# A change to a kernel

A Trainium2 kernel in raw Bass. Each change is traced through the code before it is run; then its result is given, and at the end why.

## The inputs

From the reference program:

~~~python
kernel_name = 'mk_adj_preln_d2_adj_r2_e2e5a5'
~~~

The reference program's inputs, by name, type and shape:

~~~text
x: float32 [32, 256, 128]
adj: float32 [256, 256]
L0_gnn_W1: float32 [128, 128]
L0_gnn_b1: float32 [128]
L0_gnn_W2: float32 [128, 128]
L0_gnn_b2: float32 [128]
L1_gnn_Wg0: float32 [128, 128]
L1_gnn_bg0: float32 [128]
L1_gnn_Wg1: float32 [128, 128]
L1_gnn_bg1: float32 [128]
L1_gnn_Wih: float32 [4, 512, 128]
L1_gnn_Whh: float32 [4, 512, 128]
L1_gnn_bih: float32 [4, 512]
L1_gnn_bhh: float32 [4, 512]
~~~

## The kernel

This version passes the check below. Parts that the changes do not touch are left out, as marked.

~~~python
from contextlib import ExitStack
import concourse.bass as bass
from concourse import mybir
F32 = mybir.dt.float32
BF16 = mybir.dt.bfloat16
ALU = mybir.AluOpType
ACT = mybir.ActivationFunctionType
AX = mybir.AxisListType
P = 128
TINY = 1e-30
E2_MIN = 1e-20
SEED = 1e-15
BIG = 1e15
MINOR_MIN = 1e-25
EPS = 1e-5
N_SKIP = 4
GATE = {"i": 0, "f": 1, "g": 2, "o": 3}
def gnn_kernel(nc, x, adj, W1, b1, W2, b2, Wg0, bg0, Wg1, bg1, Wih, Whh, bih, bhh, out):
    BATCH, N, D = x.shape
    NB = N // P
    K = N - 1
    WIDE_STEPS = P - 1
    CH = 16
    STEPS = N // 2
    ROWS = P // 2
    LANES = N // ROWS
    BLK = STEPS // 2
    NCH = BLK // CH
    WIDTH = (64, 128, 64)
    PTS = max(WIDTH)
    FINE = PTS // LANES
    SPAN = 4.0
    SWEEPS = len(WIDTH)
    CUTS = N // 16 - 1
    PAIRS = BATCH // 2
    GROUPS = BATCH // 4
    SLOTS = 4
    PHASE = {p: [(p, t, None) for t in range(p)] for p in range(2, N_SKIP + 1)}
    PHASE[1] = [(1, 0, 0), (1, 0, 1)]
    SETS = PAIRS // SLOTS
    UNITS = []
# ... lines 42 to 46 left out
    NU = len(UNITS)
    SUM_AT = (4, 70, 72, 138, 142)
    W3 = N // 3
    SIX = ((W3 + 1) // 2, W3 // 2)
    assert D == P and NB == 2
    with ExitStack() as ctx:
        def sb(name, shape, dt=F32):
            return ctx.enter_context(nc.sbuf_tensor(name, shape, dt))
        def sem(name):
            return ctx.enter_context(nc.semaphore(name))
        bank = [ctx.enter_context(nc.psum_tensor(f"bank{i}", [P, 512], F32)) for i in range(8)]
# ... lines 58 to 63 left out
        X = sb("X", [P, NB, BATCH, D])
        H = sb("H", [P, NB, BATCH, D])
        O = sb("O", [P, NB, BATCH, D])
# ... lines 67 to 70 left out
        Wl = sb("Wl", [P, 2, N_SKIP, 4, D])
        WlT = sb("WlT", [P, 2, N_SKIP, 4, D])
        adj_sb = sb("adj_sb", [P, NB, N]); adjT = sb("adjT", [P, NB, N])
        rowsum_T = sb("rowsum_T", [1, N])
# ... lines 75 to 77 left out
        A = sb("A", [P, NB, N]); V = sb("V", [P, NB, N]); tmp = sb("tmp", [P, NB, N])
# ... lines 79 to 81 left out
        NG = sb("NG", [P, N, 2]); RC = sb("RC", [P, N, 2]); sh = sb("sh", [P, N])
        junk2 = sb("junk2", [P, 2, N])
# ... lines 84 to 88 left out
        RT = sb("RT", [P, NB, N]); MT = sb("MT", [P, NB, N]); Rm = sb("Rm", [P, NB, N])
        o_rows = O[:].rearrange("p b a d -> p (b a d)").rearrange("p (r n) -> p r n", n=N)
        RVT, QT, Yn, IP = (o_rows[:, i:i + 2] for i in (24, 26, 28, 30))
        QTp = PmT
        dbc = sb("dbc", [P, N]); ne2 = sb("ne2", [P, N + 1])
# ... lines 94 to 100 left out
        R = o_rows[:, 18:22].rearrange("p r n -> p (r n)").rearrange("p (b k j) -> p b k j", b=NB, j=2)
# ... lines 102 to 109 left out
        dl4, q4, r4, gam, delta, aa, bb, zl, zr = (o_rows[:, i:j] for i, j in (
            (0, 4), (4, 8), (8, 12), (12, 14), (14, 16), (16, 18), (18, 20), (20, 22), (22, 24)))
        gmin = sb("gmin", [P, 2]); z = adj_sb; ssq = sb("ssq", [P, 2]); zn = sb("zn", [P, 2]); rn = sb("rn", [P, 2])
        nn4 = o_rows[:, 12:16]
        SEGS = 4 * (N // CH)
        uv = o_rows[:, 16:25].rearrange("p r n -> p (r n)")[:, 0:SEGS * 2 * (CH + 2)].rearrange("p (c e i) -> p c e i", e=2, i=CH + 2)
        vt_flat, pm_flat = (m[:].rearrange("p b n -> p (b n)") for m in (VT, Pm))
# ... lines 117 to 119 left out
        lead = pm_flat[:, 2 * SEGS:4 * SEGS].rearrange("p (q c e) -> p q c e", q=4, e=2)
        segm = pm_flat[:, 4 * SEGS:5 * SEGS]
        prod = sb("prod", [P, 4, 2, 2]); lmag = sb("lmag", [P, 4, 2]); lmax = sb("lmax", [P, 4])
        rec = o_rows[:, 26:31].rearrange("p r n -> p (r n)")[:, 0:4 * (N // CH) * (CH + 1)].rearrange("p (q c i) -> p q c i", q=4, i=CH + 1)
        nbs = drow
        Zk, U, UT = Gs, A, V
        cut = {n: sb(f"cut_{n}", [P, 2, CUTS]) for n in ("e", "sg", "t", "a", "b", "g", "ok", "st", "w")}
        b16 = sb("b16", [P, 2, 16]); b32 = sb("b32", [P, 2, 8]); b64 = sb("b64", [P, 2, 4]); b128 = sb("b128", [P, 2, 2])
        pick = sb("pick", [P, 2, 8]); sig = sb("sig", [P, 2]); s1 = sb("s1", [P, 2]); s2 = sb("s2", [P, 2])
        w_rows = Wl[:].rearrange("p i k g d -> p (i k g d)").rearrange("p (r n) -> p r n", n=512)
        aggs, hid = w_rows[:, 0:2], w_rows[:, 2:4]
        b2bc, bg1m = xjunk, sh; bg0m = sb("bg0m", [P, NB, D])
        bg1row = sb("bg1row", [1, D])
        third = Wl[:].rearrange("p i k g d -> p (i k g d)")[:, 0:2 * 3 * 2 * SLOTS * W3].rearrange("p (e t a w) -> p e t a w", e=2, t=3, a=2 * SLOTS)
        HT = O[:].rearrange("p b a d -> p (b a d)").rearrange("p (a n) -> p a n", n=N)
# ... lines 135 to 137 left out
        S = {n: sem(n) for n in """x_in adj_in w_in b_in lw_in consts dve_link colsum deg_rdy root0 diag_rdy drow_rdy lap_rdy
            lt_rdy adjT_rdy adjT_cp wlt_ps wlt_cp biases
            x_ready xrow_ready sig_ready root_ready g1_ready y_part y01_ready y0_ready y1_ready half_ready pb_ready p_ready c_ready
            xm_ready ym_ready vt_ready v_ready kc_ready ncp_ready sy_ready yb_ready t_ready s_ready prow_ready cx_ready gq_ready w_ready z_ready add0 add1 upd0 upd1 s_hist d0_ready seed_rdy half_upd
            ln_sum ln_mean ln_var ln_root ln_rstd ln_shift ln_norm
            wy_act wy_pool wy_pe poly_half sgn_ready chg_ready sweep_ps sweep_used ends_in corr_ready ring_ready ends_ps down_cp loc_in loc_ps sgn_carry
            z_norm z_root z_signed zt_ps zt_cp u_ps u_cp
            hT_ps hT_cp hw_ps hw_cp l0_agg l0_hids l1_y_ps l1_z_ps l0_o l0_os l0_y l0_x ln2_stats ln2_root ln2_norm ln2_relu
            l1_agg l1_aggs l1_y l1_ys l1_agg2 l1_agg2s l1_z l1_zs bgm_ps
            third_rdy gate_ps gate_act cell_rdy tanh_rdy h_rdy ig_rdy tr_ps out_add out_dma""".split()}
        block = ctx.enter_context(nc.Block())
        def ring_a(j):
            return (j - 1) % 16
        def ring_u(j):
            return 16 + (j - 1) % 16
        def ring_v(j):
            return 32 + (j + 1) % 4
        def halves(t):
            return t.rearrange("p (b n) -> p b n", b=NB)
        def window(c, p, t, part):
            if part is not None:
                return HT[:, 2 * c + part:2 * c + part + 1, :]
            if p == 2:
                return HT[:, 2 * c:2 * c + 2, t * P:(t + 1) * P]
            if p == 3:
                q = c % SLOTS
                return third[:, c // SLOTS % 2, t, 2 * q:2 * q + 2, :]
            o = (t % 2) * P
            return HT[:, 2 * c:2 * c + 2, o + t // 2:o + P:2]
        def sixth(rows, t, s):
            r, i = (3 * s + t) % 2, (3 * s + t) // 2
            return HT[:, rows, r * P + i:r * P + i + 3 * (SIX[s] - 1) + 1:3]
        def gate_at(p, q, i):
            n = 256 if p == 1 else 2 * (N // p)
            if p == 4:
                return bank[2 * q][:, n * i:n * (i + 1)]
            return bank[2 * q + i // 2][:, 256 * (i % 2):256 * (i % 2) + n]
# ... lines 175 to 199 left out
        def _(pool):
# ... lines 201 to 229 left out
            def begin_sweep():
                for row, rows, val in ((14, 1, 0.0), (15, 1, 1.0), (30, 1, 0.0), (31, 2, 1.0), (33, 1, 0.0)):
                    ins = g.memset(poly[:, row:row + rows], val)
                ins.then_inc(S["ring_ready"], 1)
# ... lines 234 to 266 left out
            def wy(i):
                act, me = S["wy_act"], S["wy_pool"]
                if i == 0:
                    pool.wait_ge(act, 1)
                    pool.wait_ge(S["v_ready"], K)
                    for b in range(NB):
                        ins = g.tensor_tensor(Vh[:, b], V[:, b], sc[:], ALU.mult)
                    ins.then_inc(me, 1)
                elif i == 1:
                    pool.wait_ge(act, 2)
                    g.affine_select(out=Pm[:], in_=Gs[:], compare_op=ALU.is_gt, fill=0.0, base=0,
                                    pattern=[[-P, NB], [1, N]], channel_multiplier=-1).then_inc(me, 1)
                elif i == 2:
                    pool.wait_ge(act, 4)
                    g.tensor_tensor(RT[:], ident[:], PmT[:], ALU.subtract).then_inc(me, 1)
                    g.tensor_tensor(MT[:], ident[:], PmT[:], ALU.add).then_inc(me, 1)
                elif i == 21:
                    pool.wait_ge(act, 30)
                    g.tensor_tensor(QTp[:].rearrange("p b (r i) -> p b i r", r=2), QT[:].rearrange("p b (i r) -> p b i r", r=2),
                                    ident[:].rearrange("p b (i r) -> p b i r", r=2), ALU.add).then_inc(me, 1)
            wy(0)
            pool.wait_ge(S["b_in"], 16 * 7)
            g.tensor_tensor(gate_b[:], gate_in[:, 0], gate_in[:, 1], ALU.add).then_inc(S["biases"], 1)
            for i in range(1, 22):
                wy(i)
                if i in (2 * NCH, 4 * NCH):
                    s = i // (2 * NCH)
                    pool.wait_ge(S["corr_ready"], s)
                    pool.wait_ge(S["sgn_ready"], 2 * NCH * s)
                    begin_sweep()
            for gr in range(SETS):
                pool.wait_ge(S["h_rdy"], UNITS.index((gr, (2, 1, None), SLOTS - 1)) + 1)
                rows = slice(2 * SLOTS * gr, 2 * SLOTS * (gr + 1))
                for t in range(3):
# ... lines 301 to 304 left out
        def _(act):
            a = nc.scalar.activation
            act.wait_ge(S["adjT_rdy"], 1)
            for j in range(NB):
                a(adjT[:, j].rearrange("p (r b i) -> p b i r", r=2, b=NB), bank[6][:, j * N:(j + 1) * N].rearrange("p (b i r) -> p b i r", b=NB, r=2),
                  ACT.Copy).then_inc(S["adjT_cp"], 1)
            act.wait_ge(S["deg_rdy"], 1)
            a(sq[:], deg[:], ACT.Sqrt).then_inc(S["root0"], 1)
            def norm1(k):
                for first, what in zip(SUM_AT, ("sum", "mean", "var", "root", "norm")):
# ... lines 315 to 351 left out
            def evac(dst, src, scale=1.0):
                a(dst[:], halves(bank[src][:]), ACT.Copy, scale=scale).then_inc(S["wy_act"], 1)
            def wy(i):
                if 1 <= i <= 21:
                    act.wait_ge(S["wy_pe"], i)
                if i == 1:
                    evac(Gs, 1); evac(VT, 2)
                elif i == 2:
                    evac(PmT, 1)
                elif 3 <= i <= 16:
                    if i % 2 == 1:
                        act.wait_ge(S["wy_pool"], 4)
                        evac(Pm, 1); evac(PmT, 2)
                    else:
                        evac(RT, 3)
                elif i == 17:
                    evac(Rm, 1, -1.0)
                elif i == 18:
                    evac(Yn, 2)
                elif i == 19:
                    evac(RT, 1)
                elif i == 20:
                    evac(RVT, 2)
                elif i == 21:
                    evac(QT, 1, -1.0)
            for s in range(SWEEPS):
                w = WIDTH[s]
                for n in range(2 * s * NCH, 2 * (s + 1) * NCH):
# ... lines 380 to 384 left out
                    if n % 2:
                        act.wait_ge(S["chg_ready"], n)
                        act.wait_ge(S["sgn_ready"], n + 1)
                        if n + 1 < 2 * (s + 1) * NCH:
                            a(sgn[:, :, 0, 0:w], sgn[:, :, CH, 0:w], ACT.Copy).then_inc(S["sgn_carry"], 1)
                        else:
                            a(sgn[:, :, 0], unit_row.unsqueeze(1).to_broadcast([P, 2, PTS]), ACT.Copy).then_inc(S["sgn_carry"], 1)
                    if 1 <= n <= 21:
                        wy(n)
                    if n % 2 == 0 and 2 <= n <= 16:
                        m = n // 2 - 1
                        act.wait_ge(S["wlt_ps"], m + 1)
                        a(WlT[:, m // 4, m % 4], bank[4 + m % 2][:].rearrange("p (g d) -> p g d", g=4), ACT.Copy).then_inc(S["wlt_cp"], 1)
                act.wait_ge(S["ends_ps"], 2 * s + 1)
                a(down[:, :, 0:w], bank[6][:, 0:2 * w].rearrange("p (i w) -> p i w", w=w), ACT.Copy).then_inc(S["down_cp"], 1)
            for c in range(PAIRS + 1):
                if c < PAIRS:
                    act.wait_ge(S["hT_ps"], c + 1)
                    if c >= 2:
                        act.wait_ge(S["hw_ps"], c - 1)
                    a(aggs[:, c % 2], bank[2 + c % 2][:], ACT.Copy).then_inc(S["hT_cp"], 1)
                if c >= 1:
                    e = c - 1
                    act.wait_ge(S["hw_ps"], e + 1)
                    a(H[:, :, 2 * e:2 * e + 2].rearrange("p b a d -> p a b d"), bank[4 + e % 2][:].rearrange("p (a b d) -> p a b d", a=2, b=NB),
                      ACT.Copy).then_inc(S["hw_cp"], 1)
            act.wait_ge(S["z_norm"], 1)
            a(zn[:], ssq[:], ACT.Sqrt).then_inc(S["z_root"], 1)
            act.wait_ge(S["zt_ps"], 1)
            a(Zk[:], halves(bank[1][:]), ACT.Copy).then_inc(S["zt_cp"], 1)
            act.wait_ge(S["u_ps"], 1)
            a(U[:], halves(bank[2][:]), ACT.Copy).then_inc(S["u_cp"], 1)
            act.wait_ge(S["u_ps"], 2)
            a(UT[:], halves(bank[3][:]), ACT.Copy).then_inc(S["u_cp"], 1)
            for c in range(PAIRS + 5):
                if c < PAIRS:
# ... lines 421 to 424 left out
                if c >= 4 and c % 2 == 0 and (c - 4) // 2 < GROUPS:
                    gr = (c - 4) // 2
                    act.wait_ge(S["ln2_stats"], gr + 1)
                    a(rstd2[:, :, 4 * gr:4 * gr + 4], mv2[:, :, 4 * gr:4 * gr + 4, 1], ACT.Sqrt).then_inc(S["ln2_root"], 1)
                if c >= 6 and c % 2 == 0:
                    gr = (c - 6) // 2
# ... lines 431 to 466 left out
            def mm256(dst, L, R, plus=()):
                for m in range(NB):
                    for b in range(NB):
                        last = mm(bank[dst][:, m * N:(m + 1) * N], L[:, b, m * P:(m + 1) * P], R[:, b, :], start=(b == 0), stop=(b == 1 and not plus))
                    for i, M in enumerate(plus):
                        last = mm(bank[dst][:, m * N:(m + 1) * N], idf, M[:, m, :], start=False, stop=(i + 1 == len(plus)))
                return last
            def tr256(dst, src):
                for b in range(NB):
                    for j in range(NB):
                        last = nc.tensor.transpose(bank[dst][:, j * N + b * P:j * N + (b + 1) * P], src[:, b, j * P:(j + 1) * P], idf)
                return last
# ... lines 479 to 526 left out
            def wy(i):
                act, pool, me = S["wy_act"], S["wy_pool"], S["wy_pe"]
                if i == 1:
                    pe.wait_ge(pool, 1)
                    mm256(1, Vh, Vh)
                    tr256(2, Vh).then_inc(me, 1)
                elif i == 2:
                    pe.wait_ge(act, 3)
                    pe.wait_ge(pool, 2)
                    tr256(1, Pm).then_inc(me, 1)
                elif i <= 16:
                    r = (i - 3) // 2
                    if i % 2 == 1:
                        pe.wait_ge(act, 4 + 3 * r)
                        mm256(1, PmT, Pm)
                        mm256(2, Pm, PmT).then_inc(me, 1)
                    else:
                        pe.wait_ge(act, 6 + 3 * r)
                        if r == 0:
                            pe.wait_ge(pool, 4)
                        mm256(3, Pm, RT, plus=(RT,)).then_inc(me, 1)
                elif i == 17:
                    pe.wait_ge(act, 25)
                    tr256(1, RT).then_inc(me, 1)
                elif i == 18:
                    pe.wait_ge(act, 26)
                    mm256(2, MT, Rm, plus=(ident, ident)).then_inc(me, 1)
                elif i == 19:
                    pe.wait_ge(act, 27)
                    mm256(1, Yn, RT).then_inc(me, 1)
                elif i == 20:
                    pe.wait_ge(act, 28)
                    mm256(2, RT, VT).then_inc(me, 1)
                elif i == 21:
                    pe.wait_ge(act, 29)
                    mm256(1, RVT, VT).then_inc(me, 1)
# ... lines 563 to 639 left out
            def aggregate(dst, c, M):
                for a_ in range(2):
                    for b in range(NB):
                        last = mm(bank[dst][:, a_ * N:(a_ + 1) * N], H[:, b, 2 * c + a_, :], M[:, b, :], start=(b == 0), stop=(b == 1))
                return last
# ... lines 645 to 696 left out
            def give_back(c, dst):
                for a_ in range(2):
                    for b in range(NB):
                        last = nc.tensor.transpose(bank[dst][:, (b * 2 + a_) * P:(b * 2 + a_ + 1) * P], HT[:, 2 * c + a_, b * P:(b + 1) * P], idf)
                last.then_inc(S["tr_ps"], 1)
# ... lines 702 to 731 left out
        def _(dve):
            v = nc.vector
            n_link = [0]
            def link(ins):
                n_link[0] += 1
                ins.then_inc(S["dve_link"], 1)
                dve.wait_ge(S["dve_link"], n_link[0])
            def mark(ins):
                n_link[0] += 1
                return ins.then_inc(S["dve_link"], 1)
# ... lines 742 to 857 left out
            link(ts(bnd[:, 2:3], bnd[:, 2:3], 1.0 / SPAN, None, ALU.mult))
            link(v.reciprocal(bnd[:, 7:8], bnd[:, 2:3]))
            link(ts(bnd[:, 3:4], bnd[:, 1:2], bnd[:, 7:8], -0.005 * SPAN, ALU.mult, ALU.add))
            step = 1.01 * SPAN / (ROWS * WIDTH[0])
            link(stt(out=bnd[:, 5:6], in0=bnd[:, 1:2], scalar=-1.0, in1=bnd[:, 0:1], op0=ALU.mult, op1=ALU.max))
            link(ts(bnd[:, 5:6], bnd[:, 5:6], bnd[:, 7:8], 8 * 2.0 ** -24, ALU.mult, ALU.mult))
            v.tensor_copy(dbh[0:ROWS], dbc[0:ROWS, 0:STEPS])
            v.tensor_copy(dbh[ROWS:P], dbc[ROWS:P, N - 1:N - 1 - STEPS:-1])
            v.tensor_copy(neh[0:ROWS], ne2[0:ROWS, 0:STEPS])
# ... lines 867 to 870 left out
            def changes(n, w):
                dve.wait_ge(S["sgn_ready"], n + 1)
                if n % 2 == 0 and n:
                    dve.wait_ge(S["sgn_carry"], n // 2)
                if n >= 2:
                    dve.wait_ge(S["sweep_ps"], n - 1)
                o = 8 * (n % 2)
                tt(chg[:, :, o:o + 8, 0:w], sgn[:, :, o + 1:o + 9, 0:w], sgn[:, :, o:o + 8, 0:w], ALU.mult).then_inc(S["chg_ready"], 1)
            def pair(j, w):
                return poly[:, ring_u(j):ring_v(j) + 1:ring_v(j) - ring_u(j), 0:w]
# ... lines 881 to 996 left out
            for o in range(2):
                rows = slice(o * ROWS, (o + 1) * ROWS)
                ins = ts(lamj[rows, :], lo[rows, o:LANES:2], 0.5 * step, bnd[rows, 2:3], ALU.add, ALU.mult)
            link(ins)
            inv = bnd[:, 7:8]
            for j in range(2):
                ts(dl4[:, j], dbc[:], lamj[:, j:j + 1], inv, ALU.subtract, ALU.mult)
                ts(dl4[:, 2 + j], dbc[:, ::-1], lamj[:, j:j + 1], inv, ALU.subtract, ALU.mult)
            link(ts(nbs[:], NG[:, :, 0], inv, -1.0, ALU.mult, ALU.mult))
            for j in range(2):
                ts(nn4[:, j], ne2[:, 0:N], inv, inv, ALU.mult, ALU.mult)
                ts(nn4[:, 2 + j], ne2[:, N:0:-1], inv, inv, ALU.mult, ALU.mult)
            dve.wait_ge(S["wy_pe"], 21)
            for e in range(2):
                v.memset(uv[:, :, e, 0], float(e))
                ins = v.memset(uv[:, :, e, 1], float(1 - e))
            link(ins)
            dseg, nseg = (m.rearrange("p q (c i) -> p (q c) i", i=CH) for m in (dl4, nn4))
            def wide(m, i):
                return m[:, :, i:i + 1].to_broadcast([P, SEGS, 2])
            tt(term1[:, 0], wide(nseg, 0), uv[:, :, :, 0], ALU.mult)
            for i in range(CH):
                mark(tt(term0, wide(dseg, i), uv[:, :, :, i + 1], ALU.mult))
                if i + 1 < CH:
                    tt(term1[:, (i + 1) % 2], wide(nseg, i + 1), uv[:, :, :, i + 1], ALU.mult)
                dve.wait_ge(S["dve_link"], n_link[0])
                link(tt(uv[:, :, :, i + 2], term0, term1[:, i % 2], ALU.add))
            for e in range(2):
# ... lines 1025 to 1032 left out
            link(v.memset(lead[:, :, 0, 0], 1.0))
            hop = seg.rearrange("p (q c) o e -> p q c o e", q=4)
            for c in range(N // CH - 1):
                link(tt(prod[:], hop[:, :, c], lead[:, :, c].unsqueeze(2).to_broadcast([P, 4, 2, 2]), ALU.mult))
                link(tt(lead[:, :, c + 1], prod[:, :, :, 0], prod[:, :, :, 1], ALU.add))
                if c % 4 == 3:
                    at_ = lead[:, :, c + 1]
                    link(stt(out=lmag[:], in0=at_, scalar=-1.0, in1=at_, op0=ALU.mult, op1=ALU.max))
                    link(v.tensor_reduce(lmax[:], lmag[:], AX.X, ALU.max))
                    link(ts(lmax[:], lmax[:], TINY, None, ALU.max))
                    link(v.reciprocal(lmax[:], lmax[:]))
                    link(tt(at_, at_, lmax[:].unsqueeze(2).to_broadcast([P, 4, 2]), ALU.mult))
            first = lead.rearrange("p q c e -> p (q c) e")
            for e in range(2):
                ins = tt(uv[:, :, e, 1:CH + 2], uv[:, :, e, 1:CH + 2], first[:, :, e:e + 1].to_broadcast([P, SEGS, CH + 1]), ALU.mult)
# ... lines 1048 to 1055 left out
            q_, r_ = (m.rearrange("p q (c i) -> p q c i", i=CH) for m in (q4, r4))
            tt(q_, pp[:, :, :, 2:CH + 2], rec[:, :, :, 0:CH], ALU.mult)
            link(tt(r_, pp[:, :, :, 1:CH + 1], rec[:, :, :, 1:CH + 1], ALU.mult))
            ts(q4, q4, BIG, -BIG, ALU.min, ALU.max)
            link(ts(r4, r4, BIG, -BIG, ALU.min, ALU.max))
            qb, rb = q4[:, 2:4, ::-1], r4[:, 2:4, ::-1]
            link(tt(gam[:], q4[:, 0:2], dl4[:, 0:2], ALU.subtract))
            link(tt(gam[:], gam[:], qb, ALU.add))
            link(tt(gam[:], gam[:], gam[:], ALU.mult))
            link(v.tensor_reduce(gmin[:], gam[:], AX.X, ALU.min))
            for j in range(2):
                link(ts(delta[:, j], gam[:, j], gmin[:, j:j + 1], None, ALU.is_le))
                link(v.tensor_tensor_scan(junk2[:, j], ones[:, 0:1].to_broadcast([P, N]), delta[:, j], 0.0, ALU.mult, ALU.add))
                link(stt(out=delta[:, j], in0=junk2[:, j], scalar=1.0, in1=delta[:, j], op0=ALU.is_le, op1=ALU.mult))
            nbb = nbs[:].unsqueeze(1).to_broadcast([P, 2, N])
            tt(aa[:], r4[:, 0:2], nbb, ALU.mult)
            v.memset(bb[:, :, 0:1], 0.0)
# ... lines 1073 to 1075 left out
                link(v.tensor_tensor_scan(zl[:, j, ::-1], aa[:, j, ::-1], delta[:, j, ::-1], 0.0, ALU.mult, ALU.add))
            link(tt(z[:], zr[:], zl[:], ALU.add))
            link(tt(z[:], z[:], delta[:], ALU.subtract))
            for j in range(2):
                ins = v.tensor_tensor_reduce(out=junk2[:, j], in0=z[:, j], in1=z[:, j], scale=1.0, scalar=0.0, op0=ALU.mult, op1=ALU.add, accum_out=ssq[:, j:j + 1])
            ins.then_inc(S["z_norm"], 1)
            dve.wait_ge(S["bgm_ps"], 1)
            v.tensor_copy(b2bc[:], bank[6][:, 0:D])
            v.tensor_copy(rowsum_T[:], bank[6][0:1, N:2 * N]).then_inc(S["biases"], 1)
            dve.wait_ge(S["bgm_ps"], 2)
            v.tensor_copy(bg0m[:], bank[5][:, 0:N].rearrange("p (b d) -> p b d", b=NB))
            v.tensor_copy(bg1m[:], bank[5][:, N:2 * N]).then_inc(S["biases"], 1)
            dve.wait_ge(S["z_root"], 1)
            link(v.reciprocal(rn[:], zn[:]))
            for j in range(2):
                link(ts(z[:, j], z[:, j], rn[:, j:j + 1], None, ALU.mult))
            e_, sg_, t_, a_, b_, g_, ok_, st_, w_ = (cut[n_][:] for n_ in ("e", "sg", "t", "a", "b", "g", "ok", "st", "w"))
            at = slice(15, 255, 16)
            nbc = nbs[:, at].unsqueeze(1).to_broadcast([P, 2, CUTS])
            link(ts(e_, off[:, at].unsqueeze(1).to_broadcast([P, 2, CUTS]), inv, None, ALU.mult))
            link(ts(sg_, nbc, 0.0, 2.0, ALU.is_ge, ALU.mult))
            link(ts(sg_, sg_, -1.0, None, ALU.add))
            link(tt(t_, sg_, z[:, :, 16:256:16], ALU.mult))
            link(tt(t_, t_, z[:, :, at], ALU.subtract))
            link(tt(a_, q4[:, 0:2, at], e_, ALU.subtract))
            link(tt(b_, q4[:, 2:4, 15:240:16][:, :, ::-1], e_, ALU.subtract))
            link(v.reciprocal(g_, a_))
            link(ts(g_, g_, BIG, -BIG, ALU.min, ALU.max))
            link(v.reciprocal(w_, b_))
            link(ts(w_, w_, BIG, -BIG, ALU.min, ALU.max))
            link(tt(g_, g_, w_, ALU.add))
            link(tt(g_, g_, e_, ALU.mult))
            link(ts(g_, g_, 1.0, None, ALU.add))
            link(stt(out=g_, in0=g_, scalar=-1.0, in1=g_, op0=ALU.mult, op1=ALU.max))
            link(ts(g_, g_, 1.0, None, ALU.max))
            link(tt(w_, t_, e_, ALU.mult))
            link(stt(out=w_, in0=w_, scalar=-1.0, in1=w_, op0=ALU.mult, op1=ALU.max))
            link(stt(out=w_, in0=w_, scalar=2.0 ** 0.5, in1=g_, op0=ALU.mult, op1=ALU.mult))
            link(ts(ok_, w_, bnd[:, 5:6], None, ALU.is_gt))
            link(ts(st_, t_, 0.0, 2.0, ALU.is_gt, ALU.mult))
            link(ts(st_, st_, -1.0, None, ALU.add))
            link(tt(ok_, ok_, st_, ALU.mult))
            link(v.tensor_reduce(b16[:], delta[:].rearrange("p s (g w) -> p s g w", w=16), AX.X, ALU.add))
            link(v.tensor_reduce(b32[:], b16[:].rearrange("p s (g w) -> p s g w", w=2), AX.X, ALU.add))
            link(v.tensor_reduce(b64[:], b32[:].rearrange("p s (g w) -> p s g w", w=2), AX.X, ALU.add))
            link(v.tensor_reduce(b128[:], b64[:].rearrange("p s (g w) -> p s g w", w=2), AX.X, ALU.add))
            link(v.tensor_copy(sig[:], ok_[:, :, 7]))
            for where, val, n_ in ((b128, ok_[:, :, 3:15:8], 2), (b64, ok_[:, :, 1:15:4], 4), (b32, st_[:, :, 0:15:2], 8)):
                link(tt(pick[:, :, 0:n_], where[:], val, ALU.mult))
                link(v.tensor_reduce(s1[:], pick[:, :, 0:n_], AX.X, ALU.add))
                link(tt(s2[:], sig[:], sig[:], ALU.mult))
                link(ts(s2[:], s2[:], -1.0, 1.0, ALU.mult, ALU.add))
                link(tt(s1[:], s1[:], s2[:], ALU.mult))
                link(tt(sig[:], sig[:], s1[:], ALU.add))
            for j in range(2):
                ins = ts(z[:, j], z[:, j], sig[:, j:j + 1], None, ALU.mult)
            ins.then_inc(S["z_signed"], 1)
            def norm2(gr):
                dve.wait_ge(S["ln2_root"], gr + 1)
                link(v.reciprocal(stats2[:, :, 4 * gr:4 * gr + 4, 0], rstd2[:, :, 4 * gr:4 * gr + 4]))
                for i in range(4 * gr, 4 * gr + 4):
                    for b in range(NB):
                        ins = ts(H[:, b, i], X[:, b, i], mv2[:, b, i, 0:1], stats2[:, b, i, 0:1], ALU.subtract, ALU.mult)
                    if i % 2:
                        ins.then_inc(S["ln2_norm"], 1)
            for c in range(1, PAIRS + 2):
                if c <= PAIRS:
                    e = c - 1
                    dve.wait_ge(S["l0_o"], e + 1)
                    tt(O[:, :, 2 * e:2 * e + 2, :], bank[4 + e % 2][:].rearrange("p (a b d) -> p b a d", a=2, b=NB),
                       b2bc[:].unsqueeze(1).unsqueeze(1).to_broadcast([P, NB, 2, D]), ALU.add).then_inc(S["l0_os"], 1)
                if c >= 3 and c % 2:
                    gr = (c - 3) // 2
# ... lines 1149 to 1191 left out
            def residual(c, src):
                dve.wait_ge(S["tr_ps"], c + 1)
                xs = X[:, :, 2 * c:2 * c + 2, :]
                tt(xs, xs, bank[src][:].rearrange("p (b a d) -> p b a d", a=2, b=NB), ALU.add).then_inc(S["out_add"], 1)
# ... lines 1196 to 1216 left out
_INS = ['x', 'adj', 'L0_gnn_W1', 'L0_gnn_b1', 'L0_gnn_W2', 'L0_gnn_b2', 'L1_gnn_Wg0', 'L1_gnn_bg0', 'L1_gnn_Wg1', 'L1_gnn_bg1',
        'L1_gnn_Wih', 'L1_gnn_Whh', 'L1_gnn_bih', 'L1_gnn_bhh']
def kernel(**inputs):
# ... lines 1220 to 1224 left out
    for name in _INS:
        a = np.ascontiguousarray(inputs[name])
        arrays[f"in_{name}"] = a
        args.append(nc.dram_tensor(f"in_{name}", a.shape, mybir.dt.from_np(a.dtype), kind="ExternalInput").ap())
    args.append(nc.dram_tensor("out_0", inputs["x"].shape, F32, kind="ExternalOutput").ap())
# ... lines 1230 to 1233 left out
~~~

## The check

Each version is built for the chip and then run in the instruction-level simulator with its race detector on. The run must end, and the outputs must be finite and agree with the reference within bounds. A version can fail by a data race, a semaphore race, a deadlock, NaN or inf, wrong values, a read of memory that it has not written, or a refusal by the build. The simulator fills memory that was never written with NaN and refuses most reads of bytes that still belong to an earlier tile.

## Change 1, to the kernel above

~~~diff
--- before.py
+++ after.py
@@ -110,7 +110,7 @@
         dl4, q4, r4, gam, delta, aa, bb, zl, zr = (o_rows[:, i:j] for i, j in (
             (0, 4), (4, 8), (8, 12), (12, 14), (14, 16), (16, 18), (18, 20), (20, 22), (22, 24)))
         gmin = sb("gmin", [P, 2]); z = adj_sb; ssq = sb("ssq", [P, 2]); zn = sb("zn", [P, 2]); rn = sb("rn", [P, 2])
-        nn4 = o_rows[:, 12:16]
+        nn4 = Wl[:].rearrange("p i k g d -> p (i k g d)")[:, 2048:2048 + 4 * N].rearrange("p (q n) -> p q n", q=4)
         SEGS = 4 * (N // CH)
         uv = o_rows[:, 16:25].rearrange("p r n -> p (r n)")[:, 0:SEGS * 2 * (CH + 2)].rearrange("p (c e i) -> p c e i", e=2, i=CH + 2)
         vt_flat, pm_flat = (m[:].rearrange("p b n -> p (b n)") for m in (VT, Pm))
@@ -123,9 +123,10 @@
         rec = o_rows[:, 26:31].rearrange("p r n -> p (r n)")[:, 0:4 * (N // CH) * (CH + 1)].rearrange("p (q c i) -> p q c i", q=4, i=CH + 1)
         nbs = drow
         Zk, U, UT = Gs, A, V
-        cut = {n: sb(f"cut_{n}", [P, 2, CUTS]) for n in ("e", "sg", "t", "a", "b", "g", "ok", "st", "w")}
-        b16 = sb("b16", [P, 2, 16]); b32 = sb("b32", [P, 2, 8]); b64 = sb("b64", [P, 2, 4]); b128 = sb("b128", [P, 2, 2])
-        pick = sb("pick", [P, 2, 8]); sig = sb("sig", [P, 2]); s1 = sb("s1", [P, 2]); s2 = sb("s2", [P, 2])
+        cut = {n: sb(f"cut_{n}", [P, 2, CUTS]) for n in ("t", "u", "ok", "st", "g", "h")}
+        fix = {n: sb(f"fix_{n}", [P, CUTS]) for n in ("e", "sg", "thr", "er")}
+        cab = sb("cab", [P, 2, 2, CUTS]); steps = sb("steps", [P, 2, CUTS + 2]); wh = sb("wh", [P, 2, CUTS])
+        sig = sb("sig", [P, 2]); s1 = sb("s1", [P, 2])
         w_rows = Wl[:].rearrange("p i k g d -> p (i k g d)").rearrange("p (r n) -> p r n", n=512)
         aggs, hid = w_rows[:, 0:2], w_rows[:, 2:4]
         b2bc, bg1m = xjunk, sh; bg0m = sb("bg0m", [P, NB, D])
@@ -141,7 +142,7 @@
             xm_ready ym_ready vt_ready v_ready kc_ready ncp_ready sy_ready yb_ready t_ready s_ready prow_ready cx_ready gq_ready w_ready z_ready add0 add1 upd0 upd1 s_hist d0_ready seed_rdy half_upd
             ln_sum ln_mean ln_var ln_root ln_rstd ln_shift ln_norm
             wy_act wy_pool wy_pe poly_half sgn_ready chg_ready sweep_ps sweep_used ends_in corr_ready ring_ready ends_ps down_cp loc_in loc_ps sgn_carry
-            z_norm z_root z_signed zt_ps zt_cp u_ps u_cp
+            pre_ready lo_ready uv_ready cut_pre q_ready cut_ab cut_rec cut_g pick_ready cut_wh z_norm z_root z_signed zt_ps zt_cp u_ps u_cp
             hT_ps hT_cp hw_ps hw_cp l0_agg l0_hids l1_y_ps l1_z_ps l0_o l0_os l0_y l0_x ln2_stats ln2_root ln2_norm ln2_relu
             l1_agg l1_aggs l1_y l1_ys l1_agg2 l1_agg2s l1_z l1_zs bgm_ps
             third_rdy gate_ps gate_act cell_rdy tanh_rdy h_rdy ig_rdy tr_ps out_add out_dma""".split()}
@@ -294,6 +295,53 @@
                     pool.wait_ge(S["corr_ready"], s)
                     pool.wait_ge(S["sgn_ready"], 2 * NCH * s)
                     begin_sweep()
+            tt = g.tensor_tensor
+            pool.wait_ge(S["pre_ready"], 1)
+            at = slice(15, 255, 16)
+            inv_ = bnd[:, 7:8].to_broadcast([P, CUTS])
+            tt(fix["e"][:], off[:, at], inv_, ALU.mult).then_inc(S["cut_pre"], 1)
+            g.tensor_scalar(fix["sg"][:], NG[:, at, 0], 0.0, 2.0, ALU.is_le, ALU.mult).then_inc(S["cut_pre"], 1)
+            g.memset(fix["thr"][:], -1.0).then_inc(S["cut_pre"], 1)
+            g.memset(steps[:, :, 0:1], 0.0)
+            g.memset(wh[:, :, 7:8], 8.0).then_inc(S["cut_pre"], 1)
+            pool.wait_ge(S["cut_pre"], 4)
+            g.tensor_scalar(fix["sg"][:], fix["sg"][:], -1.0, None, ALU.add).then_inc(S["cut_pre"], 1)
+            g.tensor_scalar(fix["thr"][:, 1:CUTS:2], bnd[:, 5:6].to_broadcast([P, CUTS // 2]), 2.0, None, ALU.mult).then_inc(S["cut_pre"], 1)
+            g.tensor_scalar(fix["er"][:], fix["e"][:], 2.0 ** 0.5, None, ALU.mult).then_inc(S["cut_pre"], 1)
+            pool.wait_ge(S["lo_ready"], 1)
+            for e in range(2):
+                g.memset(uv[:, :, e, 0], float(e))
+                ins = g.memset(uv[:, :, e, 1], float(1 - e))
+            ins.then_inc(S["uv_ready"], 1)
+            pool.wait_ge(S["q_ready"], 1)
+            pool.wait_ge(S["cut_pre"], 7)
+            e2 = fix["e"][:].unsqueeze(1).to_broadcast([P, 2, CUTS])
+            tt(cab[:, 0], q4[:, 0:2, at], e2, ALU.subtract)
+            tt(cab[:, 1], q4[:, 2:4, 15:240:16][:, :, ::-1], e2, ALU.subtract).then_inc(S["cut_ab"], 1)
+            pool.wait_ge(S["cut_rec"], 1)
+            g.tensor_scalar(cab[:], cab[:], BIG, -BIG, ALU.min, ALU.max).then_inc(S["cut_g"], 1)
+            pool.wait_ge(S["cut_g"], 1)
+            tt(cut["g"][:], cab[:, 0], cab[:, 1], ALU.add).then_inc(S["cut_g"], 1)
+            pool.wait_ge(S["cut_g"], 2)
+            tt(cut["g"][:], cut["g"][:], e2, ALU.mult).then_inc(S["cut_g"], 1)
+            pool.wait_ge(S["cut_g"], 3)
+            g.tensor_scalar(cut["h"][:], cut["g"][:], -1.0, -1.0, ALU.mult, ALU.add).then_inc(S["cut_g"], 1)
+            g.tensor_scalar(cut["g"][:], cut["g"][:], 1.0, 1.0, ALU.add, ALU.max).then_inc(S["cut_g"], 1)
+            pool.wait_ge(S["cut_g"], 5)
+            g.tensor_scalar(cut["h"][:], cut["h"][:], 1.0, None, ALU.max).then_inc(S["cut_g"], 1)
+            pool.wait_ge(S["cut_g"], 6)
+            tt(cut["g"][:], cut["g"][:], cut["h"][:], ALU.mult).then_inc(S["cut_g"], 1)
+            pool.wait_ge(S["cut_g"], 7)
+            tt(cut["g"][:], cut["g"][:], fix["er"][:].unsqueeze(1).to_broadcast([P, 2, CUTS]), ALU.mult).then_inc(S["cut_g"], 1)
+            pool.wait_ge(S["pick_ready"], 1)
+            g.tensor_scalar(steps[:, :, 1:CUTS + 2], junk2[:, :, 15:256:16], 1.0, None, ALU.min).then_inc(S["cut_wh"], 1)
+            pool.wait_ge(S["cut_wh"], 1)
+            tt(wh[:, :, 0:15:2], steps[:, :, 2:17:2], steps[:, :, 0:15:2], ALU.subtract).then_inc(S["cut_wh"], 1)
+            tt(wh[:, :, 1:15:4], steps[:, :, 4:17:4], steps[:, :, 0:13:4], ALU.subtract).then_inc(S["cut_wh"], 1)
+            tt(wh[:, :, 3:15:8], steps[:, :, 8:17:8], steps[:, :, 0:9:8], ALU.subtract).then_inc(S["cut_wh"], 1)
+            pool.wait_ge(S["cut_wh"], 4)
+            g.tensor_scalar(wh[:, :, 1:15:4], wh[:, :, 1:15:4], 2.0, None, ALU.mult)
+            g.tensor_scalar(wh[:, :, 3:15:8], wh[:, :, 3:15:8], 4.0, None, ALU.mult).then_inc(S["cut_wh"], 1)
             for gr in range(SETS):
                 pool.wait_ge(S["h_rdy"], UNITS.index((gr, (2, 1, None), SLOTS - 1)) + 1)
                 rows = slice(2 * SLOTS * gr, 2 * SLOTS * (gr + 1))
@@ -391,6 +439,12 @@
                             a(sgn[:, :, 0], unit_row.unsqueeze(1).to_broadcast([P, 2, PTS]), ACT.Copy).then_inc(S["sgn_carry"], 1)
                     if 1 <= n <= 21:
                         wy(n)
+                    if n == 20:
+                        act.wait_ge(S["pre_ready"], 1)
+                        act.wait_ge(S["wlt_ps"], 8)
+                        a(nn4[:, 0:2], ne2[:, 0:N].unsqueeze(1).to_broadcast([P, 2, N]), ACT.Copy, scale=bnd[:, 4:5])
+                        a(nn4[:, 2:4], ne2[:, N:0:-1].unsqueeze(1).to_broadcast([P, 2, N]), ACT.Copy, scale=bnd[:, 4:5])
+                        a(nbs[:], NG[:, :, 0], ACT.Copy, scale=bnd[:, 6:7]).then_inc(S["pre_ready"], 1)
                     if n % 2 == 0 and 2 <= n <= 16:
                         m = n // 2 - 1
                         act.wait_ge(S["wlt_ps"], m + 1)
@@ -408,8 +462,14 @@
                     act.wait_ge(S["hw_ps"], e + 1)
                     a(H[:, :, 2 * e:2 * e + 2].rearrange("p b a d -> p a b d"), bank[4 + e % 2][:].rearrange("p (a b d) -> p a b d", a=2, b=NB),
                       ACT.Copy).then_inc(S["hw_cp"], 1)
+            act.wait_ge(S["bgm_ps"], 1)
+            a(b2bc[:], bank[6][:, 0:D], ACT.Copy)
+            a(rowsum_T[:], bank[6][0:1, N:2 * N], ACT.Copy).then_inc(S["biases"], 1)
+            act.wait_ge(S["bgm_ps"], 2)
+            a(bg0m[:], bank[5][:, 0:N].rearrange("p (b d) -> p b d", b=NB), ACT.Copy)
+            a(bg1m[:], bank[5][:, N:2 * N], ACT.Copy).then_inc(S["biases"], 1)
             act.wait_ge(S["z_norm"], 1)
-            a(zn[:], ssq[:], ACT.Sqrt).then_inc(S["z_root"], 1)
+            a(zn[:], ssq[:], ACT.Sqrt, scale=0.25).then_inc(S["z_root"], 1)
             act.wait_ge(S["zt_ps"], 1)
             a(Zk[:], halves(bank[1][:]), ACT.Copy).then_inc(S["zt_cp"], 1)
             act.wait_ge(S["u_ps"], 1)
@@ -858,9 +918,11 @@
             link(ts(bnd[:, 2:3], bnd[:, 2:3], 1.0 / SPAN, None, ALU.mult))
             link(v.reciprocal(bnd[:, 7:8], bnd[:, 2:3]))
             link(ts(bnd[:, 3:4], bnd[:, 1:2], bnd[:, 7:8], -0.005 * SPAN, ALU.mult, ALU.add))
+            tt(bnd[:, 4:5], bnd[:, 7:8], bnd[:, 7:8], ALU.mult)
+            ts(bnd[:, 6:7], bnd[:, 7:8], -1.0, None, ALU.mult)
             step = 1.01 * SPAN / (ROWS * WIDTH[0])
             link(stt(out=bnd[:, 5:6], in0=bnd[:, 1:2], scalar=-1.0, in1=bnd[:, 0:1], op0=ALU.mult, op1=ALU.max))
-            link(ts(bnd[:, 5:6], bnd[:, 5:6], bnd[:, 7:8], 8 * 2.0 ** -24, ALU.mult, ALU.mult))
+            ts(bnd[:, 5:6], bnd[:, 5:6], bnd[:, 7:8], 8 * 2.0 ** -24, ALU.mult, ALU.mult).then_inc(S["pre_ready"], 1)
             v.tensor_copy(dbh[0:ROWS], dbc[0:ROWS, 0:STEPS])
             v.tensor_copy(dbh[ROWS:P], dbc[ROWS:P, N - 1:N - 1 - STEPS:-1])
             v.tensor_copy(neh[0:ROWS], ne2[0:ROWS, 0:STEPS])
@@ -997,20 +1059,15 @@
             for o in range(2):
                 rows = slice(o * ROWS, (o + 1) * ROWS)
                 ins = ts(lamj[rows, :], lo[rows, o:LANES:2], 0.5 * step, bnd[rows, 2:3], ALU.add, ALU.mult)
-            link(ins)
+            ins.then_inc(S["lo_ready"], 1)
+            dve.wait_ge(S["lo_ready"], 1)
             inv = bnd[:, 7:8]
             for j in range(2):
                 ts(dl4[:, j], dbc[:], lamj[:, j:j + 1], inv, ALU.subtract, ALU.mult)
                 ts(dl4[:, 2 + j], dbc[:, ::-1], lamj[:, j:j + 1], inv, ALU.subtract, ALU.mult)
-            link(ts(nbs[:], NG[:, :, 0], inv, -1.0, ALU.mult, ALU.mult))
-            for j in range(2):
-                ts(nn4[:, j], ne2[:, 0:N], inv, inv, ALU.mult, ALU.mult)
-                ts(nn4[:, 2 + j], ne2[:, N:0:-1], inv, inv, ALU.mult, ALU.mult)
-            dve.wait_ge(S["wy_pe"], 21)
-            for e in range(2):
-                v.memset(uv[:, :, e, 0], float(e))
-                ins = v.memset(uv[:, :, e, 1], float(1 - e))
-            link(ins)
+            dve.wait_ge(S["pre_ready"], 2)
+            dve.wait_ge(S["uv_ready"], 1)
+            dve.wait_ge(S["dve_link"], n_link[0])
             dseg, nseg = (m.rearrange("p q (c i) -> p (q c) i", i=CH) for m in (dl4, nn4))
             def wide(m, i):
                 return m[:, :, i:i + 1].to_broadcast([P, SEGS, 2])
@@ -1033,15 +1090,28 @@
             link(v.memset(lead[:, :, 0, 0], 1.0))
             hop = seg.rearrange("p (q c) o e -> p q c o e", q=4)
             for c in range(N // CH - 1):
-                link(tt(prod[:], hop[:, :, c], lead[:, :, c].unsqueeze(2).to_broadcast([P, 4, 2, 2]), ALU.mult))
-                link(tt(lead[:, :, c + 1], prod[:, :, :, 0], prod[:, :, :, 1], ALU.add))
-                if c % 4 == 3:
-                    at_ = lead[:, :, c + 1]
-                    link(stt(out=lmag[:], in0=at_, scalar=-1.0, in1=at_, op0=ALU.mult, op1=ALU.max))
-                    link(v.tensor_reduce(lmax[:], lmag[:], AX.X, ALU.max))
-                    link(ts(lmax[:], lmax[:], TINY, None, ALU.max))
-                    link(v.reciprocal(lmax[:], lmax[:]))
-                    link(tt(at_, at_, lmax[:].unsqueeze(2).to_broadcast([P, 4, 2]), ALU.mult))
+                m = c % 3
+                mark(tt(prod[:], hop[:, :, c], lead[:, :, c].unsqueeze(2).to_broadcast([P, 4, 2, 2]), ALU.mult))
+                n_prod = n_link[0]
+                if m == 2 and c < 13:
+                    mark(v.tensor_reduce(lmax[:], lead[:, :, c], AX.X, ALU.max, apply_absolute_value=True))
+                    n_scale = n_link[0]
+                if m == 0 and 3 <= c < 13:
+                    dve.wait_ge(S["dve_link"], n_scale)
+                    mark(v.reciprocal(lmax[:], lmax[:]))
+                    n_scale = n_link[0]
+                dve.wait_ge(S["dve_link"], n_prod)
+                mark(tt(lead[:, :, c + 1], prod[:, :, :, 0], prod[:, :, :, 1], ALU.add))
+                n_lead = n_link[0]
+                if m == 2 and c < 13:
+                    dve.wait_ge(S["dve_link"], n_scale)
+                    mark(ts(lmax[:], lmax[:], TINY, None, ALU.max))
+                    n_scale = n_link[0]
+                if m == 0 and 3 <= c < 13:
+                    dve.wait_ge(S["dve_link"], n_scale)
+                    mark(tt(hop[:, :, c + 1], hop[:, :, c + 1], lmax[:].unsqueeze(2).unsqueeze(3).to_broadcast([P, 4, 2, 2]), ALU.mult))
+                    n_lead = n_link[0]
+                dve.wait_ge(S["dve_link"], n_lead)
             first = lead.rearrange("p q c e -> p (q c) e")
             for e in range(2):
                 ins = tt(uv[:, :, e, 1:CH + 2], uv[:, :, e, 1:CH + 2], first[:, :, e:e + 1].to_broadcast([P, SEGS, CH + 1]), ALU.mult)
@@ -1056,17 +1126,27 @@
             q_, r_ = (m.rearrange("p q (c i) -> p q c i", i=CH) for m in (q4, r4))
             tt(q_, pp[:, :, :, 2:CH + 2], rec[:, :, :, 0:CH], ALU.mult)
             link(tt(r_, pp[:, :, :, 1:CH + 1], rec[:, :, :, 1:CH + 1], ALU.mult))
-            ts(q4, q4, BIG, -BIG, ALU.min, ALU.max)
+            ts(q4, q4, BIG, -BIG, ALU.min, ALU.max).then_inc(S["q_ready"], 1)
             link(ts(r4, r4, BIG, -BIG, ALU.min, ALU.max))
             qb, rb = q4[:, 2:4, ::-1], r4[:, 2:4, ::-1]
             link(tt(gam[:], q4[:, 0:2], dl4[:, 0:2], ALU.subtract))
             link(tt(gam[:], gam[:], qb, ALU.add))
             link(tt(gam[:], gam[:], gam[:], ALU.mult))
-            link(v.tensor_reduce(gmin[:], gam[:], AX.X, ALU.min))
+            mark(v.tensor_reduce(gmin[:], gam[:], AX.X, ALU.min))
+            n_min = n_link[0]
+            dve.wait_ge(S["cut_ab"], 1)
+            v.reciprocal(cab[:], cab[:]).then_inc(S["cut_rec"], 1)
+            dve.wait_ge(S["dve_link"], n_min)
             for j in range(2):
-                link(ts(delta[:, j], gam[:, j], gmin[:, j:j + 1], None, ALU.is_le))
-                link(v.tensor_tensor_scan(junk2[:, j], ones[:, 0:1].to_broadcast([P, N]), delta[:, j], 0.0, ALU.mult, ALU.add))
-                link(stt(out=delta[:, j], in0=junk2[:, j], scalar=1.0, in1=delta[:, j], op0=ALU.is_le, op1=ALU.mult))
+                mark(ts(delta[:, j], gam[:, j], gmin[:, j:j + 1], None, ALU.is_le))
+            for j in range(2):
+                dve.wait_ge(S["dve_link"], n_min + 1 + j)
+                ins = v.tensor_tensor_scan(junk2[:, j], ones[:, 0:1].to_broadcast([P, N]), delta[:, j], 0.0, ALU.mult, ALU.add)
+            ins.then_inc(S["pick_ready"], 1)
+            dve.wait_ge(S["pick_ready"], 1)
+            for j in range(2):
+                ins = stt(out=delta[:, j], in0=junk2[:, j], scalar=1.0, in1=delta[:, j], op0=ALU.is_le, op1=ALU.mult)
+            mark(ins)
             nbb = nbs[:].unsqueeze(1).to_broadcast([P, 2, N])
             tt(aa[:], r4[:, 0:2], nbb, ALU.mult)
             v.memset(bb[:, :, 0:1], 0.0)
@@ -1076,60 +1156,34 @@
                 link(v.tensor_tensor_scan(zl[:, j, ::-1], aa[:, j, ::-1], delta[:, j, ::-1], 0.0, ALU.mult, ALU.add))
             link(tt(z[:], zr[:], zl[:], ALU.add))
             link(tt(z[:], z[:], delta[:], ALU.subtract))
+            dve.wait_ge(S["cut_wh"], 1)
             for j in range(2):
                 ins = v.tensor_tensor_reduce(out=junk2[:, j], in0=z[:, j], in1=z[:, j], scale=1.0, scalar=0.0, op0=ALU.mult, op1=ALU.add, accum_out=ssq[:, j:j + 1])
             ins.then_inc(S["z_norm"], 1)
-            dve.wait_ge(S["bgm_ps"], 1)
-            v.tensor_copy(b2bc[:], bank[6][:, 0:D])
-            v.tensor_copy(rowsum_T[:], bank[6][0:1, N:2 * N]).then_inc(S["biases"], 1)
-            dve.wait_ge(S["bgm_ps"], 2)
-            v.tensor_copy(bg0m[:], bank[5][:, 0:N].rearrange("p (b d) -> p b d", b=NB))
-            v.tensor_copy(bg1m[:], bank[5][:, N:2 * N]).then_inc(S["biases"], 1)
+            t_, u_, ok_, st_, g_ = (cut[n_][:] for n_ in ("t", "u", "ok", "st", "g"))
+            dve.wait_ge(S["cut_pre"], 7)
+            link(tt(t_, fix["sg"][:].unsqueeze(1).to_broadcast([P, 2, CUTS]), z[:, :, 16:256:16], ALU.mult))
+            link(tt(t_, t_, z[:, :, 15:255:16], ALU.subtract))
+            dve.wait_ge(S["cut_g"], 8)
+            mark(tt(u_, t_, g_, ALU.mult))
+            ts(st_, t_, 0.0, 0.5, ALU.is_gt, ALU.subtract)
+            dve.wait_ge(S["dve_link"], n_link[0])
+            mark(stt(out=u_, in0=u_, scalar=-1.0, in1=u_, op0=ALU.mult, op1=ALU.max))
             dve.wait_ge(S["z_root"], 1)
-            link(v.reciprocal(rn[:], zn[:]))
-            for j in range(2):
-                link(ts(z[:, j], z[:, j], rn[:, j:j + 1], None, ALU.mult))
-            e_, sg_, t_, a_, b_, g_, ok_, st_, w_ = (cut[n_][:] for n_ in ("e", "sg", "t", "a", "b", "g", "ok", "st", "w"))
-            at = slice(15, 255, 16)
-            nbc = nbs[:, at].unsqueeze(1).to_broadcast([P, 2, CUTS])
-            link(ts(e_, off[:, at].unsqueeze(1).to_broadcast([P, 2, CUTS]), inv, None, ALU.mult))
-            link(ts(sg_, nbc, 0.0, 2.0, ALU.is_ge, ALU.mult))
-            link(ts(sg_, sg_, -1.0, None, ALU.add))
-            link(tt(t_, sg_, z[:, :, 16:256:16], ALU.mult))
-            link(tt(t_, t_, z[:, :, at], ALU.subtract))
-            link(tt(a_, q4[:, 0:2, at], e_, ALU.subtract))
-            link(tt(b_, q4[:, 2:4, 15:240:16][:, :, ::-1], e_, ALU.subtract))
-            link(v.reciprocal(g_, a_))
-            link(ts(g_, g_, BIG, -BIG, ALU.min, ALU.max))
-            link(v.reciprocal(w_, b_))
-            link(ts(w_, w_, BIG, -BIG, ALU.min, ALU.max))
-            link(tt(g_, g_, w_, ALU.add))
-            link(tt(g_, g_, e_, ALU.mult))
-            link(ts(g_, g_, 1.0, None, ALU.add))
-            link(stt(out=g_, in0=g_, scalar=-1.0, in1=g_, op0=ALU.mult, op1=ALU.max))
-            link(ts(g_, g_, 1.0, None, ALU.max))
-            link(tt(w_, t_, e_, ALU.mult))
-            link(stt(out=w_, in0=w_, scalar=-1.0, in1=w_, op0=ALU.mult, op1=ALU.max))
-            link(stt(out=w_, in0=w_, scalar=2.0 ** 0.5, in1=g_, op0=ALU.mult, op1=ALU.mult))
-            link(ts(ok_, w_, bnd[:, 5:6], None, ALU.is_gt))
-            link(ts(st_, t_, 0.0, 2.0, ALU.is_gt, ALU.mult))
-            link(ts(st_, st_, -1.0, None, ALU.add))
+            mark(tt(ok_, fix["thr"][:].unsqueeze(1).to_broadcast([P, 2, CUTS]), zn[:].unsqueeze(2).to_broadcast([P, 2, CUTS]), ALU.mult))
+            v.reciprocal(rn[:], zn[:])
+            dve.wait_ge(S["dve_link"], n_link[0])
+            link(tt(ok_, u_, ok_, ALU.is_gt))
             link(tt(ok_, ok_, st_, ALU.mult))
-            link(v.tensor_reduce(b16[:], delta[:].rearrange("p s (g w) -> p s g w", w=16), AX.X, ALU.add))
-            link(v.tensor_reduce(b32[:], b16[:].rearrange("p s (g w) -> p s g w", w=2), AX.X, ALU.add))
-            link(v.tensor_reduce(b64[:], b32[:].rearrange("p s (g w) -> p s g w", w=2), AX.X, ALU.add))
-            link(v.tensor_reduce(b128[:], b64[:].rearrange("p s (g w) -> p s g w", w=2), AX.X, ALU.add))
-            link(v.tensor_copy(sig[:], ok_[:, :, 7]))
-            for where, val, n_ in ((b128, ok_[:, :, 3:15:8], 2), (b64, ok_[:, :, 1:15:4], 4), (b32, st_[:, :, 0:15:2], 8)):
-                link(tt(pick[:, :, 0:n_], where[:], val, ALU.mult))
-                link(v.tensor_reduce(s1[:], pick[:, :, 0:n_], AX.X, ALU.add))
-                link(tt(s2[:], sig[:], sig[:], ALU.mult))
-                link(ts(s2[:], s2[:], -1.0, 1.0, ALU.mult, ALU.add))
-                link(tt(s1[:], s1[:], s2[:], ALU.mult))
-                link(tt(sig[:], sig[:], s1[:], ALU.add))
+            dve.wait_ge(S["cut_wh"], 5)
+            link(tt(ok_, ok_, wh[:], ALU.mult))
+            link(v.tensor_reduce(s1[:], ok_, AX.X, ALU.add))
+            link(ts(sig[:], s1[:], 0.0, 0.5, ALU.is_gt, ALU.subtract))
+            link(tt(sig[:], sig[:], rn[:], ALU.mult))
             for j in range(2):
                 ins = ts(z[:, j], z[:, j], sig[:, j:j + 1], None, ALU.mult)
             ins.then_inc(S["z_signed"], 1)
+            dve.wait_ge(S["biases"], 3)
             def norm2(gr):
                 dve.wait_ge(S["ln2_root"], gr + 1)
                 link(v.reciprocal(stats2[:, :, 4 * gr:4 * gr + 4, 0], rstd2[:, :, 4 * gr:4 * gr + 4]))
~~~

### Trace

1. Hunks in order.
 - `nn4` moves from O rows 12:16 to Wl elements 2048:3072.
 - The cut buffers are replaced by `cut`, `fix`, `cab`, `steps`, `wh`, `sig` and `s1`.
 - New semaphores: pre_ready, lo_ready, uv_ready, cut_pre, q_ready, cut_ab, cut_rec, cut_g, pick_ready, cut_wh.
 - Pool gains the cut arithmetic and the uv memsets after its wy loop.
 - ACT at n == 20 writes nn4 and nbs. After the pair loop it copies banks 6 and 5 to the bias buffers. The z root gets scale 0.25.
 - DVE writes bnd columns 4 and 6 and signals pre_ready from column 5.
 - DVE replaces `link(ins)` on lamj by lo_ready, and drops the nbs, nn4 and uv writes together with their links and the wy_pe wait.
 - The lead recurrence scales `hop` instead of `lead`.
 - The gamma, delta and scan chain is reordered, and the cut and sign arithmetic is rewritten. A wait for biases 3 is added.

2. Space and place of nn4. Wl holds 2·4·4·128 = 4096 elements per partition, so 2048:3072 is inside it. `aggs` and `hid` are w_rows 0:4, which is elements 0:2048, disjoint from nn4. Could the weight transposes still be reading Wl? ACT runs `act.wait_ge(S["wlt_ps"], 8)` before writing, and m runs 0..7 for n = 2..16, so eight is the last count. `third` covers 0:4080, but its SETS fill follows the h_rdy wait, much later. The new small tiles replace similar ones, so growth is small.

3. Is n == 20 reached? NCH = 64/16 = 4, so sweep 2 covers n = 16..23. It is reached once. pre_ready: DVE gives 1, and ACT waits for 1 before making it 2. Pool waits for 1 and DVE waits for 2, so no wait can be met by a wrong increment. Scales bnd[:, 4:5] and bnd[:, 6:7] are issued before the signalling column 5, on an in-order queue. Uses of bnd columns 4 and 6, and of drow, in the left-out DVE parts cannot be seen.

4. Pool counts. cut_pre: e 1, sg 2, thr 3, wh 4 (after the steps memset); wait 4; then 5, 6, 7. thr[:, 1:15:2] has seven elements, and CUTS // 2 is 7. Sign: the old nbs = −NG·inv ≥ 0 becomes NG ≤ 0, which is the same. cut_g: clamp 1, add 2, times e 3, two ops 4 and 5, max 6, product 7, times er 8; every read follows its wait. All operands are SBUF, so Pool may take them.

5. The uv memsets and the removed `dve.wait_ge(S["wy_pe"], 21)`. uv is 64·2·18 = 2304 elements, rows 16:25, so row 24 overlaps RVT, which PE reads in wy 21. Does Pool memset too soon? Its own wy(21) has `pool.wait_ge(act, 30)`, met only by ACT's evac after wy_pe 21. The memsets come later on that queue, and after lo_ready. DVE takes uv_ready before touching uv. That replaces the removed wait.

6. The same DVE hunk, instruction by instruction, with L for n_link at its start:
 - the second lamj `ts` carries lo_ready; DVE waits lo_ready 1, so lamj is complete;
 - `ts(dl4[:, j], ...)` and `ts(dl4[:, 2 + j], ...)`, four instructions for j = 0, 1, with no then_inc and no mark;
 - wait pre_ready 2, wait uv_ready 1, wait dve_link ≥ L;
 - `tt(term1[:, 0], wide(nseg, 0), uv[:, :, :, 0], ALU.mult)`;
 - `mark(tt(term0, wide(dseg, 0), uv[:, :, :, 1], ALU.mult))`, where dseg is a view of dl4.

 Which wait tells that dl4 has been written? In the earlier code it was `link(ts(nbs[:], ...))`, issued after the four, and then `link(ins)` on the memset. Both are gone. The dve_link wait uses n_link[0], which none of the four dl4 instructions advanced, so L is met by older work.

7. Could another semaphore cover it indirectly? uv_ready follows Pool's wait on lo_ready, which fires before the dl4 writes are issued. pre_ready 2 follows ACT at n == 20, which depends on nothing after dl4. Neither carries dl4's completion. The term1 product lies between writer and reader, but it is not signalled or waited on before term0 is issued. The Trainium skill's VectorE page says the DRAIN does not make a same-engine read after write safe and that a semaphore is one remedy. It also reports that one intervening DVE op removed the stale read in its measurement. That softens the danger on silicon, but it orders nothing by a semaphore, and a race detector judges by ordering. For i = 0, term0 reads dl4 element 0 of each segment in all four rows, j = 1 last included. From i = 1 the loop's own link has passed, so only the first trip is exposed.

8. Is this pattern used elsewhere in the printed code? term1 for i + 1 is read after the following `link`. q_ is followed by a linked r_. st_ and rn are read after later links. The dl4 pair stands alone as a write read with no completion wait between.

9. Lead recurrence. c runs 0..14. At c = 2 lmax is reduced from lead[2] and floored. At c = 3 it is inverted after n_scale and `hop[:, :, 4]` is scaled, with n_lead taking the last mark. At c = 4, prod reads the scaled hop after that wait. A middle trip, c = 8 and 9, does the same for hop 10. c = 14 skips through `c < 13`. prod is rewritten only after n_lead. Ordered.

10. Gamma and scans. The scan for j waits n_min + 1 + j, which matches the marks. pick_ready covers both scans. Pool reads junk2 for steps and signals cut_wh 1, and DVE waits for it before overwriting junk2. cab: Pool writes, cut_ab 1, DVE reciprocal, cut_rec 1, Pool clamps. No cycle appears.

11. wh: the stride slices have 8, 4 and 2 elements on both sides, with 17 steps columns. Weights 1, 2, 4, 8 on signs of ±0.5 keep the most significant accepted cut dominant. zn is half the norm, rn is 2/norm, and sig of ±0.5 times rn gives the normalised sign; the threshold 2·bnd5·(norm/2) agrees.

12. The bias copies on ACT read banks 5 and 6 after bgm_ps. PE's issue point for them is left out, so neither a cycle nor a bank reuse fault can be claimed.

13. Weighing. The values, counts and shared regions traced elsewhere close. The unmarked dl4 writes followed by the first term0 read have no ordering edge, on every schedule, because no wait before that read counts these writes or a DVE instruction issued after them. The forecast is a data race on dl4. The remaining doubt is whether the detector credits the one intervening DVE instruction.

Verdict before the run: it fails with a data race (chance of passing: 12 in 100).

### Result

The version failed with a data race.

~~~text
RaceCondition: Single-core race (core 0)
READ(O) without proper synchronization with prior op WRITE(O) which is DVE instruction #5153, but this READ is only synchronized with DVE instructions through #5150.
Prior Instruction I-24182 : DVE TensorScalarPtr out=[dt.float32@O_set+256:[[8192, 128], [1, 256]]] in=[dt.float32@dbc_set:[[256, 128], [1, 256]], dt.float32@lamj_set+1:[[2, 128], [1, 1]], dt.float32@bnd_set+7:[[8, 128], [1, 1]]] op0=AluOpType.subtract reverse0=False op1=AluOpType.mult reverse1=False apply_transpose=False is_tensor_scalar_addr=False is_scalar_tensor_tensor=False is_tensor_tensor_scan=False negate_second_output=False 
Current Instruction I-24188 : DVE TensorTensor out=[dt.float32@Pm_set:[[512, 128], [1, 128]]] in=[dt.float32@O_set:[[8192, 128], [16, 64], [0, 2]], dt.float32@O_set+4097:[[8192, 128], [18, 128]]] op=AluOpType.mult  update:S[dve_link]++1
~~~

## Trying a fix

Step 6 found it. The write #5153, with `O_set+256` and `lamj_set+1`, is `dl4[:, 1]`, third of the four. The read of `O_set`, step 16, is the first `term0`; #5150 is the last `lamj` write. A repair can count the last `dl4` write.

~~~diff
--- before.py
+++ after.py
@@ -1065,5 +1065,6 @@
             for j in range(2):
                 ts(dl4[:, j], dbc[:], lamj[:, j:j + 1], inv, ALU.subtract, ALU.mult)
-                ts(dl4[:, 2 + j], dbc[:, ::-1], lamj[:, j:j + 1], inv, ALU.subtract, ALU.mult)
+                ins = ts(dl4[:, 2 + j], dbc[:, ::-1], lamj[:, j:j + 1], inv, ALU.subtract, ALU.mult)
+            mark(ins)
             dve.wait_ge(S["pre_ready"], 2)
             dve.wait_ge(S["uv_ready"], 1)
~~~

`mark(ins)` raises `n_link[0]` with the last `dl4` write, so the existing `dve_link` wait before `term1` covers all four writes on the in-order queue. Count and wait move together, no storage is added, and Pool and ACT wait on nothing new. The remaining risk is a second fault behind this one: left-out uses of `bnd` columns 4 and 6 or of `drow`, or the new cut arithmetic. The printed waits there close. Chance of passing: 86 in 100.

The patched version passed the check.

The run confirms that one counted `dl4` write closes the reported race, and the check shows no second fault; the patched version was not run on a chip. The patch cures the fault and keeps the whole change. It also makes the first `term1` product, which does not read `dl4`, wait for it. A wait placed between that product and the first `term0` would spare it. The forecast's doubt over left-out uses of `bnd` and `drow` was a guess.

## Why change 1 failed

The rule comes from the message: a DVE read must be synchronized with the earlier DVE write, even on one in-order queue. Before the change, `link(ts(nbs[:], ...))` and the `link(ins)` on the `uv` memset were issued after the four writes, and their waits covered them.

On a chip, harm is unlikely. The VectorE page says a same-engine read after write is unsafe, yet it measured that one intervening DVE op removes the stale read. `dl4[:, 3]` and the `term1` product lie between the named pair, and `term1` also follows the last `dl4` write. That is a measurement, not a guarantee, and was not run here.

The trace in hindsight. The forecast was right. Steps 6 and 7 decided it. The result settles the doubt in step 13: the detector gives no credit for the intervening DVE instruction. Step 12 rested on left-out PE lines and step 3 left uses of `bnd` and `drow` open; the patched version, which keeps those hunks, shows no fault there in the simulator. The trace named no second fault, and the run showed none.

To carry over. When a change moves linked instructions off the Vector queue, list the unmarked writes before them that their waits covered, and check that, before the first read of each, a semaphore wait counts that write itself or a DVE compute instruction or explicit drain issued after it, or, for a read on the same queue, an explicit drain stands between them.
